# A change to a kernel

A Trainium2 kernel in Tile. Each change is traced through the code before it is run; then its result is given, and at the end why.

## The inputs

The reference program's inputs, by name, type and shape:

~~~text
x: float32 [8, 512, 512]
ctx_2048: float32 [8, 64, 512]
mask_BxS2_ik0: int32 [8, 64]
g_xattn: float32 [1]
g_ffn: float32 [1]
L0_xattn_Wq: float32 [512, 512]
L0_xattn_bq: float32 [512]
L0_xattn_Wk: float32 [512, 512]
L0_xattn_bk: float32 [512]
L0_xattn_Wv: float32 [512, 512]
L0_xattn_bv: float32 [512]
L0_xattn_Wo: float32 [512, 512]
L0_xattn_bo: float32 [512]
L0_xattn_ln_gamma: float32 [512]
L0_xattn_ln_beta: float32 [512]
L0_xattn_residual_scale: float32 []
L0_ffn_gate_w: float32 [2048, 512]
L0_ffn_gate_b: float32 [2048]
L0_ffn_val_w: float32 [2048, 512]
L0_ffn_val_b: float32 [2048]
L0_ffn_out_w: float32 [512, 2048]
L0_ffn_out_b: float32 [512]
~~~

## The kernel

This version passes the check below. Parts that the changes do not touch are left out, as marked.

~~~python
import math
from contextlib import ExitStack
import concourse.bass as bass
import concourse.tile as tile
from concourse import mybir
from concourse.masks import make_identity
from concourse._compat import with_exitstack
F32 = mybir.dt.float32
BF16 = mybir.dt.bfloat16
I32 = mybir.dt.int32
U8 = mybir.dt.uint8
AF = mybir.ActivationFunctionType
ALU = mybir.AluOpType
AX = mybir.AxisListType
P = 128
# ... lines 16 to 22 left out
def common_path(
# ... lines 24 to 43 left out
    val_w: bass.AP,
# ... lines 45 to 48 left out
):
    nc = tc.nc
    NT, D = x.shape
    T, B = mask.shape
    S = NT // B
    F = gate_w.shape[1]
    NH = 16
    HD = D // NH
    DC = D // P
    FC = F // P
    ST = S // P
    CT = B * T // P
    NW = 512
    ROWS = 32
    rsqrt_hd = 1.0 / max(math.sqrt(HD), 1e-8)
    assert D == NW and HD == 32 and T == 64 and DC == 4 and ST == 4 and F == 4 * NW
# ... lines 65 to 77 left out
    const = ctx.enter_context(tc.tile_pool(name="const", bufs=1))
    xpool = ctx.enter_context(tc.tile_pool(name="xpool", bufs=1))
    work = ctx.enter_context(tc.tile_pool(name="work", bufs=1))
    psum = ctx.enter_context(tc.tile_pool(name="psum", bufs=4, space=bass.MemoryType.PSUM))
    psum4 = ctx.enter_context(tc.tile_pool(name="psum4", bufs=4, space=bass.MemoryType.PSUM))
    dram = ctx.enter_context(tc.tile_pool(name="dram", bufs=2, space=bass.MemoryType.DRAM))
    def bank():
        return psum.tile([P, NW], F32, tag="bank", name="bank")
# ... lines 86 to 89 left out
    ones = const.tile([P, P], F32, name="ones")
    nc.gpsimd.memset(ones, 1.0)
    mhalf = const.tile([P, ST], F32, name="mhalf")
    nc.gpsimd.memset(mhalf, -0.5)
    magic = const.tile([P, 1], F32, name="magic")
    nc.gpsimd.memset(magic, MAGIC)
    nmagic = const.tile([P, 1], F32, name="nmagic")
    nc.gpsimd.memset(nmagic, -MAGIC)
    kT = const.tile([P, DC, B * T], F32, name="kT")
    vtok = const.tile([P, CT, D], F32, name="vtok")
    vx = [const.tile([P, DC, 2, HD], F32, name=f"vx{i}") for i in range(2)]
    wo_sb = const.tile([P, DC, D], F32, name="wo_sb")
    cT_in = [work.tile([P, B * T], F32, tag="prob", name="cT_in", bufs=4) for _ in range(DC)]
    wk_sb = [work.tile([P, D], F32, tag="cT", name="wk_sb", bufs=DC) for _ in range(DC)]
    wv_sb = wo_sb
    bv_bc = work.tile([P, 2, S], F32, tag="R", name="bv_bc", bufs=1)[:, 0, :]
    for c in range(DC):
        nc.sync.dma_start(out=cT_in[c], in_=cxT[c * P : (c + 1) * P, :])
        nc.sync.dma_start(out=wk_sb[c], in_=wk[c * P : (c + 1) * P, :])
# ... lines 109 to 119 stand in the diff
    scal = const.tile([P, 3], F32, name="scal")
    for i, v in enumerate((g_xattn, g_ffn, rs_in)):
        bcast(v, scal[:, i : i + 1])
    nc.sync.dma_start(out=wv_sb, in_=wv.rearrange("(c p) o -> p c o", p=P))
    bcast(bv, bv_bc)
    wq_sb = const.tile([P, DC, D], F32, name="wq_sb")
    nc.sync.dma_start(out=wq_sb, in_=wq.rearrange("(c p) o -> p c o", p=P))
    bq_sb = const.tile([P, DC], F32, name="bq_sb")
    nc.sync.dma_start(out=bq_sb, in_=bq)
    gam_bc = const.tile([P, D], F32, name="gam_bc")
    bcast(ln_gamma, gam_bc)
    bet_bc = const.tile([P, D], F32, name="bet_bc")
    bcast(ln_beta, bet_bc)
    bo_bc = const.tile([P, D], F32, name="bo_bc")
    ob_bc = const.tile([P, D], F32, name="ob_bc")
    esc = const.tile([P, B], F32, name="esc")
    esh = const.tile([P, B], F32, name="esh")
    attend_f = const.tile([P, B], F32, name="attend_f")
    most = const.tile([P, B], F32, name="most")
    def constants():
        nc.vector.tensor_copy(attend_f, mask_i)
        nc.vector.tensor_scalar(attend_f, attend_f, 0.5, None, ALU.is_gt)
        nc.vector.tensor_scalar(esc, attend_f, rsqrt_hd, None, ALU.mult)
        nc.vector.tensor_scalar(esh, attend_f, 50.0, -50.0, ALU.mult, ALU.add)
        nc.scalar.activation(tg, scal[:, 0:2], AF.Tanh)
        nc.vector.tensor_scalar(rs[:, 0:1], scal[:, 2:3], 0.0, RES_SCALE_MAX, ALU.max, ALU.min)
        nc.vector.tensor_tensor(rs[:, 1:2], rs[:, 0:1], rs[:, 0:1], ALU.mult)
        nc.vector.tensor_scalar(gam_bc, gam_bc, tg[:, 0:1], None, ALU.mult)
        nc.vector.tensor_scalar(bet_bc, bet_bc, tg[:, 0:1], None, ALU.mult)
    def sum_bounds():
        ps = bank()
        nc.tensor.matmul(ps[:, 0:B], ones, attend_f, start=True, stop=True)
        nc.vector.tensor_scalar(most, ps[:, 0:B], 0.5, 1e21, ALU.is_lt, ALU.mult)
        nc.vector.tensor_scalar(most, most, 1e9, None, ALU.add)
    tg = const.tile([P, 2], F32, name="tg")
    rs = const.tile([P, 2], F32, name="rs")
    mvall = const.tile([P, B * ST, 2], F32, name="mvall")
    ksum = const.tile([P, DC], F32, name="ksum")
    nok = const.tile([P, B], F32, name="nok")
    def rsqrt(dst, var, n=1):
# ... lines 160 to 175 stand in the diff
            hs = work.tile([P, D], F32, tag="hs", name="hs", bufs=2)
            nc.vector.tensor_scalar(
                hs, src, mv[:, t, 0:1], rstd[:, t : t + 1], ALU.subtract, ALU.mult
            )
# ... lines 180 to 185 stand in the diff
            hs = st_[b, "hs", t]
            ps = bank()
            for c in range(DC):
                nc.tensor.transpose(ps[:, c * P : (c + 1) * P], hs[:, c * P : (c + 1) * P], ident)
            nc.scalar.copy(
# ... lines 191 to 196 stand in the diff
            nc.tensor.matmul(
                ps, wq_sb[:, c, o * P : (o + 1) * P], hT[:, c, :],
                start=(c == 0), stop=(c == DC - 1),
            )
        qT = work.tile([P, S], F32, tag="qT", name="qT", bufs=DC)
        nc.scalar.activation(qT, ps, AF.Identity, bias=bq_sb[:, o : o + 1])
        st_[b, "qT", o] = qT
    def pair_up(b):
        src = vtok[(b % 2) * T : (b % 2 + 1) * T, b // 2, :].rearrange(
            "p (a e j r d) -> p e r a j d", e=2, j=2, r=2, d=HD
        )
        for q in range(2):
            dst = vx[b % 2][q * T : (q + 1) * T].rearrange("p (a e) j d -> p e a j d", e=2)
            for e in range(2):
                nc.gpsimd.tensor_copy(dst[:, e], src[:, e, q ^ e])
    def scores(b, a, pool, tag, prpool=work, prtag="prob"):
        banks = [pool.tile([P, NW], F32, tag=tag, name=tag) for _ in range(4)]
        for e in range(2):
            o = 2 * a + e
            for r, ps in enumerate(banks):
                rows = slice(r * HD, (r + 1) * HD)
                q = r % 2 ^ e
                nc.tensor.matmul(
                    ps[q * T : (q + 1) * T, :],
                    kT[rows, o, b * T : (b + 1) * T], st_[b, "qT", o][rows, :],
                    start=True, stop=True,
                )
        prs = []
        for ps in banks:
            pr = prpool.tile([P, S], F32, tag=prtag, name=prtag, bufs=4)
            nc.scalar.activation(
                pr, ps, AF.Exp, scale=esc[:, b : b + 1], bias=esh[:, b : b + 1]
            )
            prs.append(pr)
        st_[b, "pr", a] = prs
    def sums(b, a):
        banks = bank(), bank()
        for q, ps in enumerate(banks):
            for r, pr in enumerate(st_[b, "pr", a]):
                rows = slice(q * T, (q + 1) * T)
                nc.tensor.matmul(
                    ps[r * HD : (r + 1) * HD, :], ones[rows, :HD], pr[rows, :],
                    start=True, stop=True,
                )
        den = work.tile([P, 2, S], F32, tag="den", name="den", bufs=1)
        for q, ps in enumerate(banks):
            nc.scalar.copy(den[:, q, :], ps)
        rows = dram.tile([4, 2 * S], F32, tag="rows", name="rows")
        nc.sync.dma_start(out=rows, in_=den[0:P:HD].rearrange("r q n -> r (q n)"))
        dense = work.tile([P, S // 16], F32, tag="dense", name="dense", bufs=2)
        nc.sync.dma_start(out=dense, in_=rows.rearrange("r (c n) -> (r c) n", n=S // 16))
        st_[b, "dense", a] = dense
    def spread(b, a):
        if a == 0:
            st_[b, "rden"] = work.tile([P, 2, S // 16], F32, tag="rden", name="rden", bufs=2)
        rden = st_[b, "rden"][:, a, :]
        nc.vector.reciprocal(rden, st_[b, "dense", a])
        over = dram.tile([4, 2, S], F32, tag="over", name="over")
        nc.sync.dma_start(
            out=over.rearrange("r q s -> r (q s)").rearrange("r (c n) -> (r c) n", n=S // 16),
            in_=rden,
        )
        R = work.tile([P, 2, S], F32, tag="R", name="R", bufs=1)
        for r in range(4):
            nc.sync.dma_start(
                out=R[r * HD : (r + 1) * HD], in_=over[r].partition_broadcast(HD)
            )
        st_[b, "R", a] = R
    def values(b, a):
        prs, R = st_[b, "pr", a], st_[b, "R", a]
        banks = bank(), bank()
        for e in range(2):
            for r in range(4):
                q = r % 2 ^ e
                rows = slice(q * T, (q + 1) * T)
                nc.tensor.matmul(
                    banks[q][r * HD : (r + 1) * HD, :],
                    vx[b % 2][rows, 2 * a + e, r // 2, :], prs[r][rows, :],
                    start=True, stop=True,
                )
        for q, ps in enumerate(banks):
            cT = work.tile([P, S], F32, tag="cT", name="cT", bufs=DC)
            nc.vector.tensor_tensor(cT, ps, R[:, q, :], ALU.mult)
            st_[b, "cT", 2 * a + q] = cT
# ... lines 281 to 287 left out
    def project_out(b, t):
        mv = mvall[:, b * ST + t, :]
        ps = bank()
        for c in range(DC):
            nc.tensor.matmul(
                ps, st_[b, "cT", c][:, t * P : (t + 1) * P], wo_sb[:, c, :],
                start=(c == 0), stop=(c == DC - 1),
            )
        if t == 0:
            st_[b, "d"] = work.tile([P, ST, D], F32, tag="d", name="d")
        d = st_[b, "d"][:, t, :]
        nc.vector.tensor_tensor(d, ps, bo_bc, ALU.add)
        st = work.tile([P, 6], F32, tag="lnd_st", name="lnd_st", bufs=2)
        nc.vector.bn_stats(st, d)
        nc.vector.bn_aggr(mv, st)
        nc.vector.scalar_tensor_tensor(d, d, mv[:, 0:1], gam_bc, ALU.subtract, ALU.mult)
    def add_delta(b):
        a = work.tile([P, ST], F32, tag="lnd_a", name="lnd_a", bufs=2)
        nc.vector.tensor_scalar(
            a, mvall[:, b * ST : (b + 1) * ST, 1], rs[:, 1:2], None, ALU.mult
        )
        rsqrt(a, a, ST)
        nc.vector.tensor_scalar(a, a, rs[:, 0:1], None, ALU.mult)
        for t in range(ST):
            xs = xt[b * ST + t]
            nc.vector.scalar_tensor_tensor(
                xs, st_[b, "d"][:, t, :], a[:, t : t + 1], xs, ALU.mult, ALU.add
            )
    def verdict():
        chk = work.tile([P, 4], F32, tag="chk", name="chk")
        ok = work.tile([P, B], F32, tag="chk_n", name="chk_n")
        nc.vector.tensor_scalar(ok, nok, DC * 16 - 0.5, None, ALU.is_gt)
        nc.vector.tensor_reduce(chk[:, 0:1], ok, AX.X, ALU.min)
        for i, t in enumerate((mvall.rearrange("p t s -> p (t s)"), ksum)):
            fin = work.tile([P, t.shape[1]], F32, tag=f"fin{i}", name=f"fin{i}")
            nc.vector.tensor_scalar(fin, t, 0.0, 0.0, ALU.mult, ALU.is_equal)
            nc.vector.tensor_reduce(chk[:, i + 1 : i + 2], fin, AX.X, ALU.min)
        nc.vector.tensor_reduce(chk[:, 3:4], chk[:, 0:3], AX.X, ALU.add)
        nc.vector.tensor_scalar(chk[:, 3:4], chk[:, 3:4], 2.5, None, ALU.is_lt)
        ps = bank()
        nc.tensor.matmul(ps[:, 0:1], ones, chk[:, 3:4], start=True, stop=True)
        nc.vector.tensor_copy(bad, ps[:, 0:1])
    FP8 = mybir.dt.float8e4
    weights = {}
    gw = const.tile([P, 3], F32, name="gw")
    unit = const.tile([P, 3], F32, name="unit")
    for name, chunks in (("gate", DC), ("val", DC), ("out", FC)):
        weights[name] = const.tile([P, chunks, F * DC // chunks], FP8, name=f"{name}_tern")
    def ternary_load(name, w, chunks):
        per = chunks // DC
        part = []
        for q in range(DC):
            raw = stage.tile([P, F], F32, tag="wraw", name="wraw", bufs=DC)
            nc.sync.dma_start(
                out=raw.rearrange("p (c n) -> p c n", c=per),
                in_=w[q * per * P : (q + 1) * per * P, :].rearrange("(c p) n -> p c n", p=P),
            )
            part.append(raw)
        acc = stage.tile([P, DC], F32, tag="acc", name="acc", bufs=2)
        half = stage.tile([P, 3], F32, tag="half", name="half", bufs=2)
        st_[name] = part, half, acc
    def magnitude(name, q):
        part, _, acc = st_[name]
        junk = stage.tile([P, F], FP8, tag="junk", name="junk")
        nc.scalar.activation(
            junk, part[q], AF.Abs, accum_out=acc[:, q : q + 1], saturate=False
        )
    def mean(i, name):
        _, half, acc = st_[name]
        tot = stage.tile([P, 1], F32, tag="tot", name="tot", bufs=2)
        nc.vector.tensor_reduce(tot, acc, AX.X, ALU.add)
        ps = bank()
        nc.tensor.matmul(ps[:, 0:1], ones, tot, start=True, stop=True)
        g = gw[:, i : i + 1]
        nc.vector.tensor_scalar(g, ps[:, 0:1], 1.0 / (F * D), 1e-5, ALU.mult, ALU.max)
        nc.vector.tensor_scalar(half[:, 0:1], g, 0.5, None, ALU.mult)
        nc.vector.tensor_scalar(half[:, 1:2], g, -0.5, None, ALU.mult)
        nc.vector.reciprocal(half[:, 2:3], g)
    def ternary(name, q, rounded):
        part, half, _ = st_[name]
        flat = weights[name].rearrange("p c n -> p (c n)").rearrange("p (q m) -> p q m", q=DC)
        if rounded:
            w = part[q]
            nc.scalar.activation(w, w, AF.Identity, scale=half[:, 2:3], bias=magic)
            nc.scalar.activation(flat[:, q, :], w, AF.Sign, bias=nmagic, saturate=False)
            return
        neg = stage.tile([P, F], BF16, tag="wneg", name="wneg")
        nc.vector.tensor_scalar(neg, part[q], half[:, 1:2], None, ALU.is_lt)
        nc.vector.scalar_tensor_tensor(
            flat[:, q, :], part[q], half[:, 0:1], neg, ALU.is_gt, ALU.subtract, saturate=False
        )
    brow = const.tile([4 * ROWS, 2, NW], BF16, name="brow")
    def bias_load():
        bt = stage.tile([P, 2 * NW], F32, tag="bt", name="bt")
        nc.sync.dma_start(out=bt, in_=gv_rows)
        st_["bt"] = bt
    def bias_rows():
        bt = st_["bt"]
        rg = stage.tile([P, 1], F32, tag="rg", name="rg")
        m3 = stage.tile([P, 3], F32, tag="m3", name="m3")
        for r in range(4):
            rows = slice(r * ROWS, (r + 1) * ROWS)
            nc.vector.reciprocal(rg[rows, :], gw[rows, r % 2 : r % 2 + 1])
# ... lines 391 to 398 left out
        for i in range(3):
            bp = stage.tile([P, 2 * NW], BF16, tag="wneg", name="bp")
# ... lines 401 to 410 left out
    nc.gpsimd.memset(u, 0.0)
    def ffn_stats(b, step):
        if step == 0:
            mv = fp.tile([P, ST, 2], F32, tag="ln2_mv", name="ln2_mv", bufs=2)
            rstd = fp.tile([P, ST], F32, tag="ln2_r", name="ln2_r", bufs=2)
            nm = fp.tile([P, ST], F32, tag="ln2_n", name="ln2_n", bufs=2)
            gx = fp.tile([P, ST], F32, tag="x_g", name="x_g", bufs=2)
            st_[b, "ln2"] = mv, rstd, nm, gx
        mv, rstd, nm, gx = st_[b, "ln2"]
        if step < 2:
            for i in range(2 * step, 2 * step + 2):
                st = fp.tile([P, 6], F32, tag="ln2_st", name="ln2_st", bufs=2)
                nc.vector.bn_stats(st, xt[b * ST + i])
                nc.vector.bn_aggr(mv[:, i, :], st)
            if step:
                nc.vector.tensor_scalar(nm, mv[:, :, 0], -1.0, None, ALU.mult)
                rsqrt(rstd, mv[:, :, 1], ST)
            return
# ... lines 429 to 435 stand in the diff
            return
        if step < 5:
            for i in range(2 * step - 6, 2 * step - 4):
                nc.vector.tensor_reduce(
                    gx[:, i : i + 1], st_[b, "h2", i], AX.X, ALU.max, apply_absolute_value=True
                )
            return
        nc.vector.tensor_tensor(gx, gx, rstd, ALU.mult)
        nc.vector.tensor_scalar(gx, gx, 1e-5, 1.0 / QMAX, ALU.max, ALU.mult)
        s = fp.tile([P, ST], F32, tag="x_s", name="x_s", bufs=2)
        nc.vector.reciprocal(s, gx)
        nc.vector.tensor_tensor(rstd, rstd, s, ALU.mult)
        sgv = fp.tile([P, 2, ST], F32, tag="sgv", name="sgv", bufs=2)
        for i in range(2):
            nc.vector.tensor_scalar(sgv[:, i, :], gx, unit[:, i : i + 1], None, ALU.mult)
        ub = fp.tile([P, ST, 3], BF16, tag="ub", name="ub", bufs=2)
        ur = fp.tile([P, ST], F32, tag="ur", name="ur", bufs=2)
        nc.vector.tensor_copy(ub[:, :, 0], s)
        nc.vector.tensor_tensor(ur, s, ub[:, :, 0], ALU.subtract)
        nc.vector.tensor_copy(ub[:, :, 1], ur)
        nc.vector.tensor_tensor(ub[:, :, 2], ur, ub[:, :, 1], ALU.subtract)
        for r in range(4):
            nc.gpsimd.tensor_copy(
                u[:, :, r * ROWS : r * ROWS + 9].rearrange("p g (j i) -> p g j i", i=3),
                ub.unsqueeze(3).to_broadcast([P, ST, 3, 3]),
            )
        uT = fp.tile([P, ST, P], BF16, tag="uT", name="uT", bufs=2)
        nc.sync.dma_start_transpose(out=uT, in_=u.rearrange("p g k -> p (g k)"))
        st_[b, "in"] = rstd, sgv, uT
    def ffn_in(b, i):
        h2, s = st_[b, "h2", i], st_[b, "in"][0]
        nc.scalar.activation(h2, h2, AF.Identity, scale=s[:, i : i + 1], bias=magic)
        xq = fp.tile([P, D], BF16, tag="xq", name="xq", bufs=2)
        nc.vector.tensor_scalar(xq, h2, MAGIC, None, ALU.subtract)
        xqT = fp.tile([P, DC, P], BF16, tag="xqT", name="xqT", bufs=2)
# ... lines 471 to 482 stand in the diff
        for r, ps in enumerate(four):
            cols = slice((2 * jj + r // 2) * NW, (2 * jj + r // 2 + 1) * NW)
            w = weights["val" if r % 2 else "gate"]
            for c in range(DC):
                nc.tensor.matmul(
                    ps, xqT[:, c, :], w[:, c, cols], start=False, stop=(c == DC - 1)
                )
        for k in range(2):
            cols = slice((2 * jj + k) * NW, (2 * jj + k + 1) * NW)
            gate = fp.tile([P, NW], F32, tag="gate", name="gate", bufs=3)
            nc.scalar.activation(gate, four[2 * k], AF.Silu, scale=sgv[:, 0, i : i + 1])
            nc.vector.scalar_tensor_tensor(
                h[:, cols], four[2 * k + 1], sgv[:, 1, i : i + 1], gate, ALU.mult, ALU.mult
            )
    def ffn_quant(b, i):
        h = st_[b, "h", i]
        gx = fp.tile([P, 1], F32, tag="h_g", name="h_g", bufs=4)
        nc.vector.tensor_reduce(gx, h, AX.X, ALU.max, apply_absolute_value=True)
        nc.vector.tensor_scalar(gx, gx, 1e-5, 1.0 / QMAX, ALU.max, ALU.mult)
        s = fp.tile([P, 1], F32, tag="h_s", name="h_s", bufs=4)
        nc.vector.reciprocal(s, gx)
        so = fp.tile([P, 1], F32, tag="so", name="so", bufs=4)
        nc.gpsimd.tensor_tensor(so, gx, unit[:, 2:3], ALU.mult)
        st_[b, "so", i] = so
        st_[b, "h_s", i] = s
    def ffn_quant2(b, i):
        h, s = st_[b, "h", i], st_[b, "h_s", i]
        for half in range(2):
            cols = slice(half * F // 2, (half + 1) * F // 2)
# ... lines 512 to 518 stand in the diff
        t = b * ST + i
        ps = bank()
        for c in range(FC):
            hqT = st_[b, "hqT", i, c // (FC // 2)]
            nc.tensor.matmul(
                ps, hqT[:, c % (FC // 2), :], weights["out"][:, c, :],
                start=(c == 0), stop=(c == FC - 1),
            )
        o = fp.tile([P, D], F32, tag="o", name="o", bufs=2)
        nc.vector.scalar_tensor_tensor(o, ps, st_[b, "so", i], xt[t], ALU.mult, ALU.add)
        nc.sync.dma_start(out=out[t * P : (t + 1) * P, :], in_=o)
# ... lines 530 to 540 stand in the diff
            nc.tensor.matmul(
                kbanks[o], wk_sb[c][:, o * P : (o + 1) * P], cT_in[c],
                start=(c == 0), stop=(c == DC - 1),
            )
    for o in range(DC):
        nc.scalar.activation(
            kT[:, o, :], kbanks[o], AF.Identity, bias=bk_sb[:, o : o + 1],
            accum_out=ksum[:, o : o + 1],
        )
    constants()
    for t in range(0, ST, 2):
        ln1(0, t, t + 1)
        ln1_turn(0, t, t + 1)
    for t in range(CT):
        ps = bank()
        for c in range(DC):
            nc.tensor.matmul(
                ps, cT_in[c][:, t * P : (t + 1) * P], wv_sb[:, c, :],
                start=(c == 0), stop=(c == DC - 1),
            )
        nc.vector.tensor_tensor(vtok[:, t, :], ps, bv_bc, ALU.add)
        magnitude("gate", t)
    for r in range(4):
        src = wo.rearrange("(c g p) n -> g p c n", g=4, p=HD)[r]
        dst = wo_sb[r * HD : (r + 1) * HD]
        if r % 2 == 0:
            nc.sync.dma_start(out=dst, in_=src)
            continue
# ... lines 569 to 583 stand in the diff
        if done[name] < len(tiles):
            part(*tiles[done[name]])
# ... lines 586 to 685 stand in the diff
        project_out(b, 0)
# ... lines 687 to 804 stand in the diff
    ctx: ExitStack,
    tc: tile.TileContext,
    x: bass.AP,
    cx: bass.AP,
    mask: bass.AP,
    g_xattn: bass.AP,
    g_ffn: bass.AP,
    rs_in: bass.AP,
    wq: bass.AP,
    wk: bass.AP,
    wv: bass.AP,
    wo: bass.AP,
    bq: bass.AP,
    bk: bass.AP,
    bv: bass.AP,
    bo: bass.AP,
    ln_gamma: bass.AP,
    ln_beta: bass.AP,
    gate_w: bass.AP,
    gate_b: bass.AP,
    val_w: bass.AP,
# ... lines 826 to 829 left out
):
    nc = tc.nc
    NT, D = x.shape
    T, B = mask.shape
    S = NT // B
    F = gate_b.shape[0]
    NH = 16
    HD = D // NH
    DC = D // P
    FC = F // P
    ST = S // P
    NTILE = NT // P
    CT = B * T // P
    NW = 512
    rsqrt_hd = 1.0 / max(math.sqrt(HD), 1e-8)
    bound = 50.0 / rsqrt_hd
    assert D == NW and HD == 32 and T == 64 and DC == 4 and ST == 4
    const = ctx.enter_context(tc.tile_pool(name="const", bufs=1))
    wtern = ctx.enter_context(tc.tile_pool(name="wtern", bufs=1))
    x_lo = ctx.enter_context(tc.tile_pool(name="x_lo", bufs=1))
    psum = ctx.enter_context(tc.tile_pool(name="psum", bufs=8, space=bass.MemoryType.PSUM))
    def bank(dtype=F32):
        return psum.tile([P, NW if dtype == F32 else 2 * NW], dtype, tag="bank", name="bank")
# ... lines 853 to 863 left out
    xt = [
        x_lo.tile([P, D], F32, tag=f"x{i}", name=f"x{i}") for i in range(N_LO * ST)
    ]
    def load_x(b):
        for t in range(b * ST, (b + 1) * ST):
            nc.sync.dma_start(out=xt[t], in_=x[t * P : (t + 1) * P, :])
    def rsqrt(dst, var, n=1):
        nc.vector.tensor_scalar(dst, var, EPS, None, ALU.add)
        nc.gpsimd.tensor_tensor(dst, dst, mhalf[:, :n], ALU.pow)
# ... lines 873 to 882 left out
    work = attn.enter_context(tc.tile_pool(name="work", bufs=1))
# ... lines 884 to 897 left out
    load_x(0)
# ... lines 899 to 926 left out
    tg = const.tile([P, 2], F32, name="tg")
    nc.scalar.activation(tg, scal[:, 0:2], AF.Tanh)
# ... lines 929 to 931 left out
    nc.vector.tensor_scalar(gam_bc, gam_bc, tg[:, 0:1], None, ALU.mult)
    nc.vector.tensor_scalar(bet_bc, bet_bc, tg[:, 0:1], None, ALU.mult)
    def layernorm_stats(src, tag):
        st = work.tile([P, 6], F32, tag=f"{tag}_st", name=f"{tag}_st", bufs=2)
        nc.vector.bn_stats(st, src)
        mv = work.tile([P, 2], F32, tag=f"{tag}_mv", name=f"{tag}_mv", bufs=6)
        nc.vector.bn_aggr(mv, st)
        return mv
    def ln1(b):
        hT = work.tile([P, DC, S], F32, tag="T8", name="hT")
        for t in range(ST):
            src = xt[b * ST + t]
            mv = layernorm_stats(src, "ln1")
            rstd = work.tile([P, 1], F32, tag="ln1_r", name="ln1_r", bufs=4)
            rsqrt(rstd, mv[:, 1:2])
            hs = work.tile([P, D], F32, tag="hs", name="hs", bufs=2)
            nc.vector.tensor_scalar(hs, src, mv[:, 0:1], rstd, ALU.subtract, ALU.mult)
            nc.gpsimd.tensor_tensor(src, src, bet_bc, ALU.add)
            ps = bank()
            for c in range(DC):
                nc.tensor.transpose(ps[:, c * P : (c + 1) * P], hs[:, c * P : (c + 1) * P], ident)
            nc.scalar.copy(
                hT[:, :, t * P : (t + 1) * P], ps.rearrange("p (c t) -> p c t", c=DC)
            )
        return hT
    def queries(hT):
        qT = work.tile([P, DC, S], F32, tag="qT", name="qT")
        for o in range(DC):
            ps = bank()
            for c in range(DC):
                nc.tensor.matmul(
                    ps, wq_sb[:, c, o * P : (o + 1) * P], hT[:, c, :],
                    start=(c == 0), stop=(c == DC - 1),
                )
            raw = work.tile([P, S], F32, tag="raw", name="q_raw", bufs=2)
            nc.scalar.activation(raw, ps, AF.Identity, bias=bq_sb[:, o : o + 1])
            nan_to_num(qT[:, o, :], raw, work)
        return qT
    def pair_up(b):
        for h in range(P // HD):
            rows = slice(h * HD, (h + 1) * HD)
            nc.gpsimd.tensor_copy(
                kp[rows, :, (h % 2) * T : (h % 2 + 1) * T], kT[rows, :, b * T : (b + 1) * T]
            )
        src = vtok[(b % 2) * T : (b % 2 + 1) * T, b // 2, :].rearrange(
            "p (n h d) -> p n h d", h=2, d=HD
        )
        for hh in range(2):
            nc.scalar.copy(vp[hh * T : (hh + 1) * T, :, hh, 0:HD], src[:, :, hh, :])
    def attend(b, qT):
        ctok = work.tile([P, ST, D], F32, tag="ctok", name="ctok")
        for o in range(DC):
            pr = work.tile([P, 2, S], F32, tag="prob", name="prob", bufs=2)
            for j in range(2):
                rows = slice(j * 2 * HD, (j + 1) * 2 * HD)
                ps = bank()
# ... lines 988 to 991 left out
            for half in range(2):
                ps = bank()
                pc = ps[:, : 4 * 2 * (HD + 1)].rearrange("p (t n d) -> p t n d", t=2, d=HD + 1)
                for i in range(2):
                    t = half * 2 + i
# ... lines 997 to 1005 left out
                nc.vector.tensor_tensor(
                    ctok[:, half * 2 : half * 2 + 2, o * P : (o + 1) * P].rearrange(
# ... lines 1008 to 1014 left out
    def ctx_T(ctok):
        cT = work.tile([P, DC, S], F32, tag="T8", name="cT")
        for t in range(ST):
            ps = bank()
# ... lines 1019 to 1026 left out
    def project_out(b, cT):
        for t in range(ST):
            ps = bank()
# ... lines 1030 to 1038 left out
            mv = layernorm_stats(d, "lnd")
            a = work.tile([P, 1], F32, tag="lnd_a", name="lnd_a", bufs=4)
            nc.vector.tensor_scalar(a, mv[:, 1:2], rs[:, 1:2], None, ALU.mult)
            rsqrt(a, a)
            nc.vector.tensor_scalar(a, a, rs[:, 0:1], None, ALU.mult)
            nc.vector.scalar_tensor_tensor(d, d, mv[:, 0:1], gam_bc, ALU.subtract, ALU.mult)
            xs = xt[b * ST + t]
            nc.vector.scalar_tensor_tensor(xs, d, a, xs, ALU.mult, ALU.add)
    weights = {}
    gw = const.tile([P, 3], F32, name="gw")
    def ternary(i, name, w, chunks):
# ... lines 1050 to 1054 left out
        acc = stage.tile([P, DC], F32, tag="acc", name="acc", bufs=2)
        for q in range(DC):
            raw = stage.tile([P, F], F32, tag="wraw", name="wraw", bufs=DC)
# ... lines 1058 to 1063 left out
        tot = stage.tile([P, 1], F32, tag="tot", name="tot", bufs=2)
        nc.vector.tensor_reduce(tot, acc, AX.X, ALU.add)
        ps = bank()
        nc.tensor.matmul(ps[:, 0:1], ones, tot, start=True, stop=True)
        g = gw[:, i : i + 1]
        nc.vector.tensor_scalar(g, ps[:, 0:1], 1.0 / (F * D), 1e-5, ALU.mult, ALU.max)
        half = stage.tile([P, 2], F32, tag="half", name="half", bufs=2)
        nc.vector.tensor_scalar(half[:, 0:1], g, 0.5, None, ALU.mult)
        nc.vector.tensor_scalar(half[:, 1:2], g, -0.5, None, ALU.mult)
        for q in range(DC):
            neg = stage.tile([P, F], BF16, tag="wneg", name="wneg", bufs=1)
            nc.vector.tensor_scalar(neg, part[q], half[:, 1:2], None, ALU.is_lt)
            nc.vector.scalar_tensor_tensor(
                flat[:, q, :], part[q], half[:, 0:1], neg, ALU.is_gt, ALU.subtract
# ... lines 1078 to 1082 left out
    for c in range(CT):
        ps = bank()
# ... lines 1085 to 1087 left out
    for o in range(DC):
        ps = bank()
# ... lines 1090 to 1097 left out
    for t in range(CT):
        ps = bank()
# ... lines 1100 to 1109 left out
    stage = staging.enter_context(tc.tile_pool(name="stage", bufs=1, side="right"))
    for b in range(B):
        if b == N_LO - 1:
            staging.close()
            x_hi = ctx.enter_context(tc.tile_pool(name="x_hi", bufs=1, side="right"))
            for i in range(N_LO * ST, NTILE):
                xt.append(x_hi.tile([P, D], F32, tag=f"x{i}", name=f"x{i}"))
        if b + 1 < B:
            load_x(b + 1)
        if b == 0:
            hT = ln1(0)
        pair_up(b)
        qT = queries(hT)
        if b == 0:
            ternary(0, "gate", gate_w, DC)
        ctok = attend(b, qT)
        if b == 0:
            ternary(1, "val", val_w, DC)
        cT = ctx_T(ctok)
        project_out(b, cT)
        if b == 1:
            ternary(2, "out", out_w, FC)
        if b + 1 < B:
            hT = ln1(b + 1)
    attn.close()
    fp = ctx.enter_context(tc.tile_pool(name="fp", bufs=1))
# ... lines 1136 to 1139 left out
    ob_bc = fp.tile([P, D], F32, name="ob_bc")
    bcast(out_b, ob_bc)
    nc.vector.tensor_scalar(ob_bc, ob_bc, tg[:, 1:2], None, ALU.mult)
    unit = fp.tile([P, 3], F32, name="unit")
    nc.vector.tensor_scalar(unit, gw, 1.0 / QMAX, None, ALU.mult)
    nc.vector.tensor_scalar(unit[:, 2:3], unit[:, 2:3], tg[:, 1:2], None, ALU.mult)
    wg, wv_t, wo_t = weights["gate"], weights["val"], weights["out"]
# ... lines 1147 to 1154 left out
    def ffn_in(t):
        xs = xt[t]
        st = fp.tile([P, 6], F32, tag="ln2_st", name="ln2_st", bufs=2)
        nc.vector.bn_stats(st, xs)
        mv = fp.tile([P, 2], F32, tag="ln2_mv", name="ln2_mv", bufs=2)
        nc.vector.bn_aggr(mv, st)
        rstd = fp.tile([P, 1], F32, tag="ln2_r", name="ln2_r", bufs=2)
        rsqrt(rstd, mv[:, 1:2])
        h2 = fp.tile([P, D], F32, tag="h2", name="h2", bufs=2)
        nc.vector.tensor_scalar(h2, xs, mv[:, 0:1], rstd, ALU.subtract, ALU.mult)
        nc.gpsimd.tensor_tensor(xs, xs, ob_bc, ALU.add)
        gx, s = scale_of(h2, "x")
        sgv = fp.tile([P, 2], F32, tag="sgv", name="sgv", bufs=4)
        nc.vector.tensor_scalar(sgv, unit[:, 0:2], gx, None, ALU.mult)
        nc.vector.tensor_scalar(h2, h2, s, MAGIC, ALU.mult, ALU.add)
        xq = fp.tile([P, D], BF16, tag="xq", name="xq", bufs=2)
        nc.vector.tensor_scalar(xq, h2, MAGIC, None, ALU.subtract)
        ps = bank(BF16)
# ... lines 1173 to 1177 left out
    def ffn_mid(xqT, sgv):
        h = fp.tile([P, F], F32, tag="h", name="h", bufs=3)
        for j in range(F // NW):
            cols = slice(j * NW, (j + 1) * NW)
            pg, pv = bank(), bank()
# ... lines 1183 to 1191 left out
            val = fp.tile([P, NW], F32, tag="val", name="val", bufs=4)
            nc.vector.scalar_tensor_tensor(
                val, pv, sgv[:, 1:2], vb_bc[:, cols], ALU.mult, ALU.add
            )
            nc.gpsimd.tensor_tensor(h[:, cols], h[:, cols], val, ALU.mult)
        gx, s = scale_of(h, "h")
        so = fp.tile([P, 1], F32, tag="so", name="so", bufs=4)
        nc.vector.tensor_scalar(so, gx, unit[:, 2:3], None, ALU.mult)
# ... lines 1200 to 1203 left out
    def ffn_out(t, hq, so):
        hqT = fp.tile([P, FC, P], BF16, tag="hqT", name="hqT", bufs=2)
        per = 2 * NW // P
        for q in range(FC // per):
            ps = bank(BF16)
# ... lines 1209 to 1213 left out
            nc.scalar.copy(
                hqT[:, q * per : (q + 1) * per, :].rearrange("p c t -> p (c t)"), ps
            )
        ps = bank()
        for c in range(FC):
            nc.tensor.matmul(ps, hqT[:, c, :], wo_t[:, c, :], start=(c == 0), stop=(c == FC - 1))
        o = fp.tile([P, D], F32, tag="o", name="o", bufs=3)
        nc.vector.scalar_tensor_tensor(o, ps, so, xt[t], ALU.mult, ALU.add)
# ... lines 1222 to 1224 left out
    for t in range(NTILE):
        mid = ffn_mid(*ready)
        if t + 1 < NTILE:
            ready = ffn_in(t + 1)
        if last is not None:
            ffn_out(*last)
        last = (t, *mid)
    ffn_out(*last)
# ... lines 1233 to 1236 left out
):
    nc = tc.nc
    with tc.tile_pool(name="flag", bufs=1) as flag:
# ... lines 1240 to 1249 left out
):
# ... lines 1251 to 1254 left out
    B, S, D = x.shape
# ... lines 1256 to 1267 left out
    args = {
# ... lines 1269 to 1288 left out
        "val_w": turned(L0_ffn_val_w),
# ... lines 1290 to 1305 left out
~~~

## The check

Each version is built for the chip and then run in the instruction-level simulator with its race detector on. The run must end, and the outputs must be finite and agree with the reference within bounds. A version can fail by a data race, a semaphore race, a deadlock, NaN or inf, wrong values, a read of memory that it has not written, or a refusal by the build. The simulator fills memory that was never written with NaN and refuses most reads of bytes that still belong to an earlier tile. Tile gives a tile its slot at its first write; tiles of one tag take their slots in the order in which the code first writes them, while other ready work may be reordered; a deadlock over slots is found when the kernel is built.

## Change 1, to the kernel above

~~~diff
--- before.py
+++ after.py
@@ -109,11 +109,12 @@
     bk_sb = const.tile([P, DC], F32, name="bk_sb")
     nc.sync.dma_start(out=bk_sb, in_=bk)
     xt = {}
-    def load_x(b):
-        for t in range(b * ST, (b + 1) * ST):
-            xt[t] = xpool.tile([P, D], F32, tag="x", name="x", bufs=16)
-            nc.sync.dma_start(out=xt[t], in_=x[t * P : (t + 1) * P, :])
-    load_x(0)
+    def load_x(*ts):
+        for t in ts:
+            if t < B * ST:
+                xt[t] = xpool.tile([P, D], F32, tag="x", name="x", bufs=16)
+                nc.sync.dma_start(out=xt[t], in_=x[t * P : (t + 1) * P, :])
+    load_x(*range(ST))
     mask_i = const.tile([P, B], I32, name="mask_i")
     for hh in range(2):
         nc.sync.dma_start(out=mask_i[hh * T : (hh + 1) * T, :], in_=mask)
@@ -160,16 +161,23 @@
         nc.vector.tensor_scalar(dst, var, EPS, None, ALU.add)
         nc.gpsimd.tensor_tensor(dst, dst, mhalf[:, :n], ALU.pow)
     st_ = {}
-    def ln1_stats(b):
-        mv = work.tile([P, ST, 2], F32, tag="ln1_mv", name="ln1_mv", bufs=2)
-        for t in range(ST):
+    def ln1_stats(b, *ts):
+        if b >= B:
+            return
+        if 0 in ts:
+            mv = work.tile([P, ST, 2], F32, tag="ln1_mv", name="ln1_mv", bufs=2)
+            rstd = work.tile([P, ST], F32, tag="ln1_r", name="ln1_r", bufs=2)
+            st_[b, "ln1"] = mv, rstd
+        mv, rstd = st_[b, "ln1"]
+        for t in ts:
             st = work.tile([P, 6], F32, tag="ln1_st", name="ln1_st", bufs=2)
             nc.vector.bn_stats(st, xt[b * ST + t])
             nc.vector.bn_aggr(mv[:, t, :], st)
-        rstd = work.tile([P, ST], F32, tag="ln1_r", name="ln1_r", bufs=2)
-        rsqrt(rstd, mv[:, :, 1], ST)
-        st_[b, "ln1"] = mv, rstd
+        if ST - 1 in ts:
+            rsqrt(rstd, mv[:, :, 1], ST)
     def ln1(b, *ts):
+        if b >= B:
+            return
         mv, rstd = st_[b, "ln1"]
         for t in ts:
             src = xt[b * ST + t]
@@ -180,6 +188,8 @@
             nc.gpsimd.tensor_tensor(src, src, bet_bc, ALU.add)
             st_[b, "hs", t] = hs
     def ln1_turn(b, *ts):
+        if b >= B:
+            return
         if 0 in ts:
             st_[b, "hT"] = work.tile([P, DC, S], F32, tag="hT", name="hT")
         for t in ts:
@@ -191,6 +201,8 @@
                 st_[b, "hT"][:, :, t * P : (t + 1) * P], ps.rearrange("p (c t) -> p c t", c=DC)
             )
     def queries(b, o):
+        if b >= B:
+            return
         hT = st_[b, "hT"]
         ps = bank()
         for c in range(DC):
@@ -429,7 +441,7 @@
         if step == 2:
             for i in range(ST):
                 xs = xt[b * ST + i]
-                h2 = fp.tile([P, D], F32, tag="h2", name="h2", bufs=ST)
+                h2 = fp.tile([P, D], F32, tag="h2", name="h2", bufs=ST + 1)
                 nc.scalar.activation(h2, xs, AF.Identity, bias=nm[:, i : i + 1])
                 nc.gpsimd.tensor_tensor(xs, xs, ob_bc, ALU.add)
                 st_[b, "h2", i] = h2
@@ -471,12 +483,12 @@
         nc.sync.dma_start_transpose(out=xqT, in_=xq)
         st_[b, "xqT", i] = xqT
         st_[b, "h", i] = None
-    def ffn_mid(b, i, jj):
+    def ffn_mid(b, i, jj, pool=psum4, tag="four"):
         xqT, sgv, uT = st_[b, "xqT", i], *st_[b, "in"][1:]
         if jj == 0:
             st_[b, "h", i] = fp.tile([P, F], F32, tag="h", name="h", bufs=2)
         h = st_[b, "h", i]
-        four = [psum4.tile([P, NW], F32, tag="four", name="four") for _ in range(4)]
+        four = [pool.tile([P, NW], F32, tag=tag, name=tag) for _ in range(4)]
         for r, ps in enumerate(four):
             rows = slice(r * ROWS, (r + 1) * ROWS)
             nc.tensor.matmul(ps, uT[rows, i, :], brow[rows, jj, :], start=True, stop=False)
@@ -512,7 +524,8 @@
             hq = fp.tile([P, F // 2], BF16, tag="hq", name="hq", bufs=2)
             nc.scalar.activation(h[:, cols], h[:, cols], AF.Identity, scale=s, bias=magic)
             nc.vector.tensor_scalar(hq, h[:, cols], MAGIC, None, ALU.subtract)
-            hqT = fp.tile([P, FC // 2, P], BF16, tag="hqT", name="hqT", bufs=2)
+            pool, tag, bufs = (work, "prob", 4) if i and b == B - 1 else (fp, "hqT", 2)
+            hqT = pool.tile([P, FC // 2, P], BF16, tag=tag, name="hqT", bufs=bufs)
             nc.sync.dma_start_transpose(out=hqT, in_=hq)
             st_[b, "hqT", i, half] = hqT
     def ffn_out(b, i):
@@ -530,11 +543,11 @@
     staging, fp = ExitStack(), None
     stage = staging.enter_context(tc.tile_pool(name="stage", bufs=1, side="right"))
     ternary_load("gate", gate_w, DC)
-    load_x(1)
+    load_x(*range(ST, 2 * ST))
     bias_load()
     bcast(bo, bo_bc)
     bcast(out_b, ob_bc)
-    ln1_stats(0)
+    ln1_stats(0, *range(ST))
     kbanks = [bank() for _ in range(DC)]
     for c in range(DC):
         for o in range(DC):
@@ -569,15 +582,10 @@
         for q in range(2):
             nc.sync.dma_start(out=dst[:, q::2, :], in_=src[:, 1 - q :: 2, :])
     pair_up(0)
+    ln1_stats(1, *range(ST))
     queries(0, 0)
     queries(0, 1)
     mean(0, "gate")
-    ternary("gate", 0, False)
-    queries(0, 2)
-    ternary("gate", 1, True)
-    ternary("gate", 2, False)
-    queries(0, 3)
-    ternary_load("val", val_w, DC)
     tiles = [(f, i) for f in range(B) for i in range(ST)]
     done = {"in": 0, "mid": 0, "max": 0, "quant": 0, "out": 0}
     def take(name, part):
@@ -586,100 +594,90 @@
             done[name] += 1
     def tile_in():
         take("in", ffn_in)
-    def tile_mid(half):
-        ffn_mid(*tiles[done["mid"]], half)
+    def tile_mid(half, *home):
+        ffn_mid(*tiles[done["mid"]], half, *home)
         done["mid"] += half
     def tile_max():
         take("max", ffn_quant)
     def tile_quant():
         take("quant", ffn_quant2)
     def tile_out():
-        if done["out"] < done["quant"]:
-            take("out", ffn_out)
-    def ln1_of(b, *ts):
-        if b < B:
-            ln1(b, *ts)
-    def turn_of(b, *ts):
-        if b < B:
-            ln1_turn(b, *ts)
-    def query(b, o):
-        if b < B:
-            queries(b, o)
+        take("out", ffn_out)
     def attend_first():
-        ln1_stats(1)
+        scores(0, 0, psum4, "four")
+        ternary("gate", 0, False)
+        queries(0, 2)
+        ternary("gate", 1, True)
+        sums(0, 0)
         ln1(1, 0, 1)
-        scores(0, 0, psum4, "four")
+        queries(0, 3)
+        ternary("gate", 2, False)
         ternary("gate", 3, True)
+        ternary_load("val", val_w, DC)
+        scores(0, 1, psum4, "four", stage, "prob2")
         ln1_turn(1, 0, 1)
         ln1(1, 2, 3)
-        sums(0, 0)
+        spread(0, 0)
         ln1_turn(1, 2, 3)
-        scores(0, 1, psum4, "four", stage, "prob2")
-        query(1, 0)
+        sums(0, 1)
+        queries(1, 0)
         magnitude("val", 0)
         magnitude("val", 1)
-        spread(0, 0)
-        sums(0, 1)
-        query(1, 1)
+        queries(1, 1)
         magnitude("val", 2)
-        query(1, 2)
         magnitude("val", 3)
         spread(0, 1)
         values(0, 0)
-        query(1, 3)
         mean(1, "val")
+        values(0, 1)
         ternary("val", 0, False)
         ternary("val", 1, True)
-        values(0, 1)
+        pair_up(1)
+        project_out(0, 0)
         ternary("val", 2, False)
         ternary("val", 3, True)
         ternary_load("out", out_w, FC)
-        load_x(2)
-        pair_up(1)
-        for t in range(ST):
+        load_x(*range(2 * ST, 3 * ST))
+        for t in range(1, ST):
             project_out(0, t)
-            magnitude("out", t)
         sum_bounds()
         check_sums(0)
-        ln1_stats(2)
-        ln1(2, 0, 1)
-        add_delta(0)
-    def last_weights(step):
-        if step == 0:
-            mean(2, "out")
-            bias_rows()
-        if step == 1:
-            ternary("out", 0, False)
-            ternary("out", 1, True)
-        if step == 2:
-            ternary("out", 2, False)
-            ternary("out", 3, True)
-            nc.vector.tensor_scalar(ob_bc, ob_bc, tg[:, 1:2], None, ALU.mult)
-            nc.vector.tensor_copy(unit, gw)
-            nc.vector.tensor_scalar(unit[:, 2:3], unit[:, 2:3], tg[:, 1:2], None, ALU.mult)
     def attend_second(b):
         nonlocal fp
         scores(b, 0, psum4, "four")
+        add_delta(b - 1)
+        ln1_stats(b + 1, *range(ST))
+        queries(b, 2)
+        sums(b, 0)
+        queries(b, 3)
+        ln1(b + 1, 0, 1)
+        magnitude("out", 0)
+        magnitude("out", 1)
+        scores(b, 1, psum4, "four", stage, "prob2")
         ln1_turn(b + 1, 0, 1)
         ln1(b + 1, 2, 3)
-        sums(b, 0)
-        ln1_turn(b + 1, 2, 3)
-        query(b + 1, 0)
-        last_weights(0)
-        scores(b, 1, psum4, "four", stage, "prob2")
-        query(b + 1, 1)
         spread(b, 0)
         sums(b, 1)
-        last_weights(1)
-        query(b + 1, 2)
+        ln1_turn(b + 1, 2, 3)
+        magnitude("out", 2)
+        magnitude("out", 3)
+        queries(b + 1, 0)
+        bias_rows()
+        queries(b + 1, 1)
+        spread(b, 1)
         values(b, 0)
-        spread(b, 1)
-        query(b + 1, 3)
-        last_weights(2)
+        mean(2, "out")
         values(b, 1)
+        ternary("out", 0, False)
+        ternary("out", 1, True)
+        ternary("out", 2, False)
+        ternary("out", 3, True)
+        nc.vector.tensor_scalar(ob_bc, ob_bc, tg[:, 1:2], None, ALU.mult)
+        nc.vector.tensor_copy(unit, gw)
+        nc.vector.tensor_scalar(unit[:, 2:3], unit[:, 2:3], tg[:, 1:2], None, ALU.mult)
         staging.close()
         fp = ctx.enter_context(tc.tile_pool(name="fp", bufs=1, side="right"))
-        load_x(b + 2)
+        load_x(*range(3 * ST, 4 * ST))
         for step in range(6):
             ffn_stats(b - 1, step)
         pair_up(b + 1)
@@ -687,118 +685,104 @@
         tile_in()
         project_out(b, 1)
         tile_in()
+        project_out(b, 2)
         tile_mid(0)
-        project_out(b, 2)
+        project_out(b, 3)
         tile_mid(1)
-        tile_max()
-        project_out(b, 3)
-        tile_mid(0)
-        tile_quant()
         check_sums(b)
-        ln1_stats(b + 2)
-        ln1_of(b + 2, 0, 1)
+        ln1_stats(b + 2, 0, 1, 2)
     def attend(b):
         scores(b, 0, psum, "bank")
+        tile_max()
+        ln1_stats(b + 1, 3)
         add_delta(b - 1)
-        if b == 2:
-            turn_of(b + 1, 0, 1)
-            tile_mid(1)
-            tile_out()
-            tile_max()
-            ln1_of(b + 1, 2, 3)
-            sums(b, 0)
-            tile_in()
-            tile_mid(0)
-            tile_quant()
-        else:
-            tile_mid(0)
-            turn_of(b + 1, 0, 1)
-            sums(b, 0)
-            ln1_of(b + 1, 2, 3)
-        tile_in()
-        tile_out()
-        ffn_stats(b - 1, 0)
-        tile_mid(1)
-        ffn_stats(b - 1, 1)
-        turn_of(b + 1, 2, 3)
-        tile_max()
-        query(b + 1, 0)
-        spread(b, 0)
-        ffn_stats(b - 1, 2)
+        queries(b, 2)
         tile_quant()
         tile_mid(0)
-        ffn_stats(b - 1, 3)
-        query(b + 1, 1)
-        ffn_stats(b - 1, 4)
-        ffn_stats(b - 1, 5)
-        values(b, 0)
+        tile_in()
+        sums(b, 0)
+        ln1(b + 1, 0, 1)
+        ffn_stats(b - 1, 0)
+        queries(b, 3)
+        ffn_stats(b - 1, 1)
         tile_mid(1)
-        tile_in()
-        scores(b, 1, psum, "bank")
+        spread(b, 0)
+        ln1_turn(b + 1, 0, 1)
+        ln1(b + 1, 2, 3)
         tile_max()
         tile_out()
+        load_x((b + 2) * ST)
         tile_quant()
+        values(b, 0)
         tile_mid(0)
-        sums(b, 1)
-        query(b + 1, 2)
+        ffn_stats(b - 1, 2)
+        ln1_turn(b + 1, 2, 3)
+        scores(b, 1, psum, "bank")
+        ffn_stats(b - 1, 3)
+        queries(b + 1, 0)
         tile_in()
         tile_mid(1)
+        ffn_stats(b - 1, 4)
+        sums(b, 1)
         tile_max()
         tile_out()
-        if b + 2 < B:
-            load_x(b + 2)
+        load_x((b + 2) * ST + 1)
+        tile_quant()
+        ffn_stats(b - 1, 5)
+        tile_mid(0)
         spread(b, 1)
+        queries(b + 1, 1)
+        tile_in()
+        tile_mid(1)
+        ln1_stats(b + 2, 0)
+        tile_max()
+        tile_out()
+        load_x((b + 2) * ST + 2)
         tile_quant()
         values(b, 1)
         tile_mid(0)
-        query(b + 1, 3)
-        tile_in()
-        tile_mid(1)
+        ln1_stats(b + 2, 1)
         if b + 1 < B:
             pair_up(b + 1)
         project_out(b, 0)
-        tile_max()
+        tile_in()
+        project_out(b, 1)
         tile_out()
-        tile_quant()
-        project_out(b, 1)
-        if b + 2 < B:
-            ln1_stats(b + 2)
+        load_x((b + 2) * ST + 3)
         project_out(b, 2)
         check_sums(b)
         project_out(b, 3)
-        ln1_of(b + 2, 0, 1)
+        tile_mid(1)
+        ln1_stats(b + 2, 2)
     attend_first()
     attend_second(1)
     for b in range(2, B):
         attend(b)
+    add_delta(B - 1)
+    tile_max()
     tile_mid(0)
-    add_delta(B - 1)
-    tile_in()
-    tile_out()
+    tile_quant()
     ffn_stats(B - 1, 0)
     ffn_stats(B - 1, 1)
-    tile_mid(1)
+    tile_mid(1, psum, "bank")
     ffn_stats(B - 1, 2)
+    tile_in()
     tile_max()
-    verdict()
-    tile_mid(0)
+    tile_out()
+    tile_quant()
     ffn_stats(B - 1, 3)
-    tile_quant()
     ffn_stats(B - 1, 4)
     ffn_stats(B - 1, 5)
-    tile_in()
-    tile_out()
-    tile_mid(1)
-    tile_max()
+    verdict()
     while done["mid"] < len(tiles):
         tile_mid(0)
+        tile_in()
+        tile_mid(1, psum, "bank")
+        tile_max()
+        tile_out()
         tile_quant()
-        tile_in()
+    while done["out"] < len(tiles):
         tile_out()
-        tile_mid(1)
-        tile_max()
-    tile_quant()
-    tile_out()
     in_order(first)
 @with_exitstack
 def general_path(
~~~

### Trace

1. The diff, hunk by hunk.
   - `load_x(*ts)`: loads single x tiles, tag "x" with 16 slots.
   - `ln1_stats(b, *ts)`: split by tile; "ln1_mv" and "ln1_r" come with tile 0, rsqrt with tile 3. `ln1`, `ln1_turn` and `queries` return for b >= B.
   - "h2": ST to ST + 1 slots.
   - `ffn_mid`: takes a PSUM pool and tag.
   - `ffn_quant2`: may put hqT under `work`/"prob".
   - Startup: `ln1_stats(1, ...)` moves up; ternary and queries move into `attend_first`.
   - `tile_out` loses its guard; wrappers go.
   - `attend_first`, `attend_second`, `attend` and the tail are re-ordered, touching qT, hT, hs, prob, prob2, R, den, dense, cT, d, xqT, h, hqT and x.

2. Sizes. `kbanks[o]` is one 512-column bank holding B*T columns with T = 64. The result also fits `CT` = 4 and the loop `magnitude("gate", t)` over four quarters. So B = 8 and there are 32 tiles.

3. Can `tile_out` without its guard look up an hqT that does not exist? Counters are (in, mid, max, quant, out).
   - `attend_second(1)` does two ins and one full mid: (2,1,0,0,0).
   - `attend(2)`: max 1, quant 1, mid0 of tile 1, in 3, mid 2, max 2, out 1, quant 2, mid0, in 4, mid 3, max 3, out 2, quant 3, mid0, in 5, mid 4, max 4, out 3, quant 4, mid0, in 6, out 4, mid 5.
   - It ends (6,5,4,4,4), four above the start, so trips 3 to 7 repeat it; `attend(7)` ends (26,25,24,24,24).
   - Tail: max 25, quant 25, mid 26, in 27, max 26, out 25, quant 26; then each loop trip does mid0, in, mid1, max, out, quant, until mid 32, out 31, quant 32; the last loop gives out 32.
   
   Out never passes quant, and mid never passes in. The lookup closes.

4. hqT slots: two halves per tile in two slots. Each quant of tile t follows the out of tile t-1: quant 1, out 1, quant 2, and so on. At the end, tiles 29 to 31 use "prob", four slots of 2048 bytes ([P,8,128] bf16, equal to [P,512] fp32). The last pr tiles are read by `values(7, 1)`, well before. Six halves pass through four slots, and out of tile 29 stands before quant of tile 31. It closes.

5. xqT (2) and h (2). `ffn_in` of tile 2 follows both mids of tile 0; of tile 3, both mids of tile 1; in the tail, in of tile 27 follows mid 26, which frees tile 25. h of tile 2 at its mid0 follows quant of tile 0. Both hold throughout.

6. h2 with five slots; tile k re-uses the slot of tile k-5.
   - `attend(2)`: `ffn_stats(1, 2)` writes tiles 4 to 7, needing tiles 0 to 2 finished; in is 3. Good.
   - `attend(3)`: tiles 8 to 11 need 3 to 6; in is 7. Good.
   - Tail: `ffn_stats(B - 1, 2)` writes 28 to 31, needing 23 to 26, but in is 26, so tile 26 has not been read. Its `tile_in()` is the next line.
   
   Is that a cycle? h2 of tile 31 waits for `ffn_in` of tile 26. That reads h2 of tile 26, rstd of batch 6, "xq" and xqT's slot of tile 24, whose mids are done. Nothing there needs h2 of tile 31. Both first instructions are ScalarE activations, and ScalarE's queue is strict FIFO in the Trainium skill's PSUM page, so an emission fixed in code order would hang. Slots are given at first write, and other ready work may be placed first; the `ffn_in` activation is ready and does not first-write h2. No dependency cycle exists, so this closes, though it is the tightest place.

7. x slots (16). `load_x((b + 2) * ST)` at b = 2 loads tile 16 over tile 0 after `tile_out` made out 1; tiles 17, 18 and 19 follow out 2, 3 and 4. At b = 6, tile 32 is skipped. `ln1_stats(4, 0)` follows load 16, `(4, 1)` follows 17, `(4, 2)` follows 19, and `(4, 3)` in `attend(3)` runs rsqrt before `ln1(4, 0, 1)`. `mv` is full before `mv[:, :, 1]` is read. The stats read x before ln1 adds `bet_bc`.

8. R has one slot. In `attend_second`, `spread(b, 1)` now precedes `values(b, 0)`, the reader of R(b,0). R(1,1)'s DMAs wait for `values(1, 0)`, which needs pr(1,0), two banks, R(1,0) (written by earlier DMAs) and cT slots freed by `project_out(0, t)`. None depends on R(1,1) or a later sync DMA. In `attend`, `values(b, 0)` precedes `spread(b, 1)`. No cycle.

9. pr tiles. `scores(b, 0)` uses prob and in batches 0 and 1 `scores(b, 1)` uses prob2 in `stage`, still open until after `values(1, 1)`. In `attend`, `scores(b, 1)` re-uses prob after `values(b, 0)`. The "dense" pair is re-used from `sums(b + 1, 0)` on, after `spread(b, 1)`.

10. qT, hT, hs. `queries(1, 0)` follows `scores(0, 0)`; `queries(b, 2)` and `(b, 3)` precede `ln1_turn(b + 1, 0, 1)`, which replaces hT, and `scores(b, 1)`, which reads them. hs goes two at a time, each pair turned before the next pair is written.

11. Weights and deltas. All four gate ternaries now precede `ternary_load("val")`, val's precede "out". Magnitudes of "out" precede `mean(2, "out")`, which precedes its ternaries; `bias_rows` needs only gw columns 0 and 1, set by then. `add_delta(0)` moved into `attend_second`, before d's one slot is rewritten by `project_out(1, 0)`; `add_delta(b - 1)` precedes `ffn_stats(b - 1, 0)`. `ob_bc` and `unit` are scaled before the first `ffn_stats`.

12. Batch state. uT, sgv and rstd have two slots; `ffn_stats(b - 1, 5)` writes while tile 3 of batch b-2 is pending, so two are live. `vx[b % 2]`: `pair_up(b + 1)` follows the reads of batch b-1.

13. PSUM. `tile_mid(1, psum, "bank")` takes four "bank" tiles, one per row group, so each row tile keeps its own bank as the Trainium skill's PSUM page asks. First matmuls carry `start=True` into separate banks. Readers follow directly, so slots cycle.

14. Space: h2 gains 2 KiB in `fp`; the total cannot be formed from the printed lines. `in_order(first)` is in left-out code.

15. Weighing. The counters, slots and producers line up in every trip. The riskiest access is the tail's h2 of tile 31 over tile 26, closed by the `tile_in()` right after it, which depends on nothing behind it. A slot deadlock there, or lack of space, remains the chief doubt. A pass is expected.

Verdict before the run: it passes the check (chance of passing: 70 in 100).

### Result

The version deadlocked.

~~~text
DeadlockException: Deadlock detected!
Tile h2_5513 (needed by I-5514, InstActivation from kernel.py::445) is waiting for a slot of tag 'h2' (without tag= or offset=, a tile's tag is its name) of pool 'fp' (bufs=5); all of that tag's slots are held by h2_5004, h2_5007, h2_5504, h2_5507, h2_5510.
If the tiles on a line above must be live at the same time, raise bufs= for their tag or give some of them another tag.
  line 1286, in kernel: with tile.TileContext(nc) as tc:
~~~

## Trying a fix

Step 6 names this wait but wrongly clears it: `h2_5004` and `h2_5007` are tiles 26 and 27, `h2_5504`, `h2_5507` and `h2_5510` tiles 28 to 30, `h2_5513` tile 31. `tile_in()` must precede `ffn_stats(B - 1, 2)`; in `attend` enough reads already precede step 2.

~~~diff
--- before.py
+++ after.py
@@ -766,6 +766,6 @@
     ffn_stats(B - 1, 1)
     tile_mid(1, psum, "bank")
+    tile_in()
     ffn_stats(B - 1, 2)
-    tile_in()
     tile_max()
     tile_out()
~~~

With `tile_in()` first, `in` is 27 when step 2 runs, so tiles 23 to 26 are read and only tile 27 holds a slot beside tiles 28 to 31. The moved call re-uses the xqT slot of tile 24, whose mids are done, and needs no later work. No space is added. A later fault, such as a race that the build error hid, stays possible; the remaining counts in the tail line up. Chance of passing: 84 in 100.

The patched version passed the check.

The run confirms that `tile_in()` before `ffn_stats(B - 1, 2)` is enough with five slots; the patched version was not run on a chip. The patch cures the fault for the check. It gives up the placing of tile 26's `ffn_in` behind step 2 and keeps the rest of the change. The message also offers a larger `bufs=` for the tag; that was not tried, and the printed lines do not show whether a sixth slot fits in `fp`. Which tile each holder is rests on a count, as the message prints no tile numbers.

## Why change 1 failed

A tile's first write waits while all slots of its tag are held, by the message's own words; that other ready work may be reordered does not promise that the build brings a later reader forward. Before the change the tail's `tile_in()` stood ahead of `ffn_stats(B - 1, 2)`. It brought the tiles through `ffn_in` to 28, so four slots were enough.

On a chip. The build stops while the instructions are being ordered, so no program exists and nothing reaches a chip.

The trace in hindsight. Step 6 went wrong. It counted correctly: "writes 28 to 31, needing 23 to 26, but in is 26, so tile 26 has not been read". It then closed the place with "other ready work may be placed first; the `ffn_in` activation is ready and does not first-write h2". That work may be reordered was taken to mean that it will be. The step had itself said that an emission fixed in code order would hang, and nothing printed removed that case.

The printed code was enough to see the danger. Comparing with `attend`, where one tile is unread at the same call, shows that the fifth slot has room for exactly one. The patched version brings the tail to that same count.

Step 15 repeated the error with "closed by the `tile_in()` right after it". The counters of step 3 recount correctly, and so do the other slot counts of steps 4 and 5.

To carry over. When calls are re-ordered around a loop that first-writes several tiles of one tag, count the tiles still unread at that call plus the new ones against `bufs=`, in the tail as well as the steady trips, and, where the emission may be fixed in code order, do not let a release that stands later in the code close an excess when it needs an instruction on the engine of the waiting first write. Here the last reader of tile 26 is a VectorE `tensor_scalar`, but it needs the ScalarE activation of `ffn_in` before it.
